# A change to a kernel

A Trainium2 kernel in Tile. Each change is traced through the code before it is run; then its result is given, and at the end why.

## The inputs

The reference program's inputs, by name, type and shape:

~~~text
x: float32 [8, 256, 256]
ctx_2048: float32 [8, 256, 512]
itok_Bx1_68_817: int32 [8, 1]
mask_BxS2_fk1: float32 [8, 256]
mask_BxS2_ik0: int32 [8, 256]
mask_BxS2_if0: int32 [8, 256]
L0_attn_wq_w: float32 [256, 256]
L0_attn_wk_w: float32 [256, 256]
L0_attn_wv_w: float32 [256, 256]
L0_attn_q_norm_w: float32 [256]
L0_attn_k_norm_w: float32 [256]
L0_attn_alpha_w: float32 [1, 16384]
L0_attn_theta_w: float32 [1, 16384]
L0_attn_eta_w: float32 [1, 16384]
L0_attn_mem_w0: float32 [512, 256]
L0_attn_mem_w1: float32 [256, 512]
L0_attn_mem_ln_w: float32 [256]
L0_xattn_W_src: float32 [512, 512]
L0_xattn_b_src: float32 [512]
L0_xattn_W_tgt: float32 [256, 256]
L0_xattn_b_tgt: float32 [256]
L0_xattn_W_out: float32 [256, 512]
L0_xattn_b_out: float32 [256]
L0_ffn_Wg: float32 [8, 256, 256]
L0_ffn_Wu: float32 [8, 256, 256]
L0_ffn_Wd: float32 [8, 256, 256]
L0_ffn_Wr: float32 [256, 8]
L0_ffn_temperature: float32 [1]
L1_attn_W_toP: float32 [256, 128]
L1_attn_W_U: float32 [256, 128, 4]
L1_attn_W_F: float32 [256, 128]
L1_attn_W_V: float32 [128, 4]
L1_attn_W_lam: float32 [128, 64]
L1_attn_B_mat: float32 [128, 64]
L1_attn_C_mat: float32 [64, 128]
L1_attn_W_fromP: float32 [128, 256]
L1_xattn_b: float32 [256]
L1_ffn_router_w: float32 [32, 256]
L1_ffn_router_bias: float32 [32]
L1_ffn_gate_w: float32 [32, 128, 256]
L1_ffn_up_w: float32 [32, 128, 256]
L1_ffn_down_w: float32 [32, 256, 128]
L1_ffn_sgate_w: float32 [512, 256]
L1_ffn_sup_w: float32 [512, 256]
L1_ffn_sdown_w: float32 [256, 512]
L2_attn_Wq: float32 [256, 256]
L2_attn_Wk: float32 [256, 256]
L2_attn_Wv: float32 [256, 256]
L2_attn_Wo: float32 [256, 256]
L2_attn_ln_w: float32 [256]
L2_attn_ln_b: float32 [256]
L2_xattn_b: float32 [1]
L2_ffn_w_gate: int32 [768, 256]
L2_ffn_w_up: int32 [768, 256]
L2_ffn_w_down: int32 [256, 768]
L3_attn_Wq: float32 [256, 256]
L3_attn_bq: float32 [256]
L3_attn_Wk: float32 [256, 256]
L3_attn_bk: float32 [256]
L3_attn_Wv: float32 [256, 256]
L3_attn_bv: float32 [256]
L3_attn_Wo: float32 [256, 256]
L3_attn_bo: float32 [256]
L3_attn_Wq_lsr: float32 [16, 16, 32]
L3_attn_Wk_lsr: float32 [16, 16, 32]
L3_xattn_W_in: float32 [256, 256]
L3_xattn_b_in: float32 [256]
L3_xattn_g_res: float32 [256]
L3_xattn_g_init: float32 [512]
L3_ffn_w1: float32 [256, 1024]
L3_ffn_b1: float32 [1024]
L3_ffn_w2: float32 [1024, 256]
L3_ffn_b2: float32 [256]
~~~

## The kernel

This version passes the check below. Parts that the changes do not touch are left out, as marked.

~~~python
import math
from contextlib import ExitStack
import numpy as np
import concourse.bass as bass
import concourse.tile as tile
from concourse import mybir
from concourse._compat import with_exitstack
from concourse.masks import make_identity
F32 = mybir.dt.float32
I32 = mybir.dt.int32
BF16 = mybir.dt.bfloat16
FP16 = mybir.dt.float16
# ... lines 13 to 15 left out
AX = mybir.AxisListType
PSUM = bass.MemoryType.PSUM
P = 128
B, S, D = 8, 256, 256
N = B * S
NT = N // P
# ... lines 22 to 24 left out
BIG = 1.0e30
C_COS, C_SIN, C_DECAY, C_CAUSAL, C_IOTA, C_PIDX, C_HEADS, C_ONE17, C_BEFORE, C_END = (
# ... lines 27 to 47 left out
class Decoder:
    def __init__(self, ctx, tc, dram, out):
# ... lines 50 to 52 left out
        self.const = pool("const", 1)
# ... lines 54 to 56 left out
        self.in_order = [InOrder(tc, e) for e in (nc.tensor, nc.vector, nc.scalar, nc.gpsimd)]
        self.flip = 0
        self.side = "left"
        self.pinned, self.next, self.ready = False, None, None
        self.x = []
        for b in range(B):
            xb = self.res.tile([P, 2, D], F32, tag=f"x{b}", name=f"x{b}")
            nc.sync.dma_start(xb, dram["x"][b].rearrange("(h p) d -> p h d", p=P))
            self.x.append(xb)
        self.xn = self.res.tile([P, NT, D], F32, tag="xn", name="xn")
        self.xnT = self.res.tile([P, 2, N], F32, tag="xnT", name="xnT")
        self.ident = self.const.tile([P, P], F32, tag="ident", name="ident")
        make_identity(nc, self.ident)
        self.ones = self.filled("ones", [P, P], 1.0)
        self.minus = self.filled("minus", [P, 2], -0.5)
        self.eps5 = self.filled("eps5", [P, 1], 1e-5)
# ... lines 73 to 81 stand in the diff
        return t
    def weights(self, src, dtype=F32):
        n = src.shape[1]
        t = self.ring.tile([P, SLOT], dtype, tag="w", name="w")
        self.nc.sync.dma_start(t[:, :n], src)
        return t
    def slot(self):
        return self.ring.tile([P, SLOT], F32, tag="w", name="w")
    def row(self, name, pool, dtype=F32):
        shape = [P, self.dram[name].shape[1]]
        t = pool.tile(shape, dtype, tag=f"row_{name}", name=f"row_{name}", bufs=1)
        self.nc.scalar.dma_start(t, self.dram[name].to_broadcast(shape))
        return t
    def plain(self, name, pool):
        src = self.dram[name]
        t = pool.tile(list(src.shape), F32, tag=f"in_{name}", name=f"in_{name}", bufs=1)
        self.nc.scalar.dma_start(t, src)
        return t
    def banks(self, tc, name):
        ctx = ExitStack()
        pool = lambda n, bufs: ctx.enter_context(
            tc.tile_pool(name=f"{name}_{n}", bufs=bufs, space=PSUM, reuse_waits="tile")
        )
        heads = name in ("l0_xattn", "l1_xattn", "l2_xattn", "l3_attn")
        self.ps_t = pool("t", 1 if heads else 2)
        self.ps_m = pool("m", 6 if heads or name == "l2_attn" else 3 if name == "l0_attn" else 4)
        self.ps_a = pool("a", 1)
        self.ps_g = pool("g", 1)
        return ctx
    def turned(self, *shape):
        flat = self.ps_t.tile([P, 512], F32, tag="tp", name="tp")[:, : math.prod(shape)]
        axes = " ".join("abc"[: len(shape)])
        sizes = dict(zip("abc", shape))
        return flat.rearrange(f"p ({axes}) -> p {axes}", **sizes)
    def bank(self, *shape):
        return self.ps_m.tile([P, *shape], F32, tag="mm", name="mm")
    def mm(self, out, *pairs):
        for i, (lhsT, rhs) in enumerate(pairs):
            self.pe(self.nc.tensor.matmul(out, lhsT=lhsT, rhs=rhs, start=i == 0, stop=i == len(pairs) - 1))
    def pe(self, ins):
# ... lines 122 to 132 stand in the diff
    def transposed(self, dst, srcs):
        for g in range(0, len(srcs), 4):
            part = srcs[g : g + 4]
            ps = self.ps_t.tile([P, 512], F32, tag="tp", name="tp")
            for i, src in enumerate(part):
                self.pe(self.nc.tensor.transpose(ps[:, i * P : (i + 1) * P], src, self.ident))
            self.evac(dst[:, g * P : (g + len(part)) * P], ps[:, : len(part) * P])
# ... lines 140 to 148 stand in the diff
    def follow(self, kind):
        self.ready, self.next = self.next, self.new_norm(kind)
    def new_norm(self, kind):
        mv = self.small.tile([P, NT, 2], F32, tag="mv", name="mv", bufs=2)
        return kind, mv, self.small.tile([P, NT], F32, tag="rstd", name="rstd", bufs=2)
    def following(self, b, bank=None, norm=None):
        (scale, eps, whole), mv, rstd = norm or self.next
        ts = slice(2 * b, 2 * b + 2)
        def measure(h):
            _, vector, _, _ = self.engines()
            stats = self.small.tile([P, 6], F32, tag="stats", name="stats")
            vector.bn_stats(stats, self.x[b][:, h, :])
            vector.bn_aggr(mv[:, 2 * b + h, :], stats)
        def root():
            _, _, _, gpsimd = self.engines()
            gpsimd.tensor_scalar(rstd[:, ts], mv[:, ts, 1], scale, eps, op0=ALU.mult, op1=ALU.add)
            gpsimd.tensor_tensor(rstd[:, ts], rstd[:, ts], self.minus, ALU.pow)
        def centre():
            _, vector, _, _ = self.engines()
# ... lines 168 to 172 left out
        def turn():
            tensor, _, scalar, _ = self.engines()
            tp = bank(4, P) if bank else self.turned(4, P)
            for i in range(4):
                k, t = i // 2, i % 2
                tensor.transpose(tp[:, i, :], self.xn[:, 2 * b + t, k * P : (k + 1) * P], self.ident)
# ... lines 179 to 181 left out
    def normed(self, blk):
        both = [self.following(b) for b in (2 * blk, 2 * blk + 1)]
        for n in range(4):
            for steps in both:
                steps[n]()
        yield
        for steps in both:
# ... lines 189 to 193 left out
    def wides(self, name, bufs, dh, ones=()):
        R = 32 if dh == 16 else 64
# ... lines 196 to 203 left out
    def groups(self, *parts):
        ps = self.turned(len(parts), S)
        for i, (dst, wide, g) in enumerate(parts):
            flat = wide.rearrange("p t h r -> p t (h r)")
            for t in range(2):
                self.pe(self.nc.tensor.transpose(
                    ps[:, i, t * P : (t + 1) * P], flat[:, t, g * P : (g + 1) * P], self.ident
                ))
        for i, (dst, wide, g) in enumerate(parts):
            self.nc.scalar.copy(dst, ps[:, i, :])
    def attend(self, pool, nh, dh, prepare, finish, scale=1.0, causal=False, beside=None, behind=None):
        nc = self.nc
        R = 32 if dh == 16 else 64
        hp = P // R
        halves = hp == 4
        lag = 10 if halves else 5
        total = B * nh
        n3 = 384 if causal else 512
        todo = {}
        at = lambda slot, fn: todo.setdefault(slot, []).append(fn)
        state, banks, ps, live_p, sums = {}, {}, {}, {}, {}
        qTs = {}
# ... lines 226 to 235 stand in the diff
            q, kT, v = state[n // nh]
            if t == 0:
                ps[n] = self.bank(512)
            r, g = rows(n, dh + 1)
# ... lines 240 to 246 stand in the diff
                return
            q = state[n // nh][0]
# ... lines 249 to 258 stand in the diff
                    to, bank.rearrange("p (t s) -> p t s", t=2), axis=AX.X, op=ALU.max, negate=True
                ))
        def weigh(m, k):
            if not 0 <= m < total:
                return
            q, kT, v = state[m // nh]
            if k == 0:
                ps[m, 1] = self.bank(512)
            r, g = rows(m, dh + 2)
# ... lines 268 to 283 stand in the diff
            acc = self.ps_a.tile([P, 512], F32, tag="acc", name="acc")[:, :S]
            for k in range(2):
                w = n3 - 256 if k else 256
                for i in range(hp):
                    r, g = rows(G * hp + i, R)
                    self.pe(nc.tensor.matmul(
                        acc[r, S - w :], lhsT=v[:, k, (G * hp + i) % nh, :],
                        rhs=live_p[G * hp + i][:, 256 * k : 256 * k + w], start=k == 0, stop=k == 1,
                    ))
            for i in range(hp):
                del live_p[G * hp + i]
            oT = pool.tile([P, S], F32, tag="oT4", name="oT4")
            nc.scalar.copy(oT, acc)
            sums[G] = oT
        def divide(G):
            b, g = G * hp // nh, G % 4
            oT = sums.pop(G)
            if g == 0:
                sums["o", b] = pool.tile([P, 2, D], F32, tag="o", name="o")
            o = sums["o", b]
            pt = self.bank(2, hp, R)
            flat = pt.rearrange("p t h r -> p t (h r)")
            for t in range(2):
                self.pe(nc.tensor.transpose(flat[:, t, :], oT[:, t * P : (t + 1) * P], self.ident))
            rden = self.small.tile([P, 2, hp], F32, tag="rden", name="rden")
            self.dve(nc.vector.reciprocal(rden, pt[:, :, :, dh]))
            self.dve(nc.vector.tensor_tensor(
                o[:, :, g * hp * dh : (g + 1) * hp * dh].rearrange("p t (h d) -> p t h d", d=dh),
                pt[:, :, :, :dh], rden.unsqueeze(3).to_broadcast([P, 2, hp, dh]), ALU.mult,
            ))
            if g == 3:
                done = finish(b, sums.pop(("o", b)), lambda wait, fn: at(now[0] + wait, fn))
                for wait, fn in zip((0, 2, 3, 6, 8) if halves else (0, 1, 1, 3, 4), self.following(b)):
                    at(now[0] + done + wait, fn)
                if behind:
                    last = now[0] + done + wait
                    behind(b, lambda wait, fn: at(last + wait, fn))
        def turn(*Gs):
            parts = []
            for i, G in enumerate(Gs):
                if 0 <= G < total // hp:
                    if i == 0:
                        qTs[G] = pool.tile([P, S], F32, tag="qT", name="qT", bufs=8)
                    parts.append((qTs[G], state[G * hp // nh][0], G % 4))
            if parts:
                self.groups(*parts)
        def ready(b, value):
            state[b] = value
        for b in range(B):
            for before, fn in prepare(b):
                at(b * nh - before, lambda b=b, fn=fn: ready(b, fn()))
            for wait, fn in beside(b) if beside else ():
                at(b * nh + wait, fn)
        count = total // hp
# ... lines 338 to 349 stand in the diff
            m = n - lag
            if halves:
                score(n, 0), weigh(m, 0), score(n - 1, 1), weigh(m - 1, 1)
                peak(n - 1), exponentials(m - 1)
            else:
                score(n, 0), weigh(m, 0), score(n, 1), weigh(m, 1)
                peak(n), exponentials(m)
            for fn in todo.pop(n, ()):
                fn()
            now[0] += 1
        self.pinned = False
    def features(self, oT, o):
        self.transposed(
            oT.rearrange("p k s -> p (k s)"),
            [o[:, t, k * P : (k + 1) * P] for k in range(2) for t in range(2)],
        )
    def top_k(self, pool, s, e, k):
# ... lines 367 to 370 left out
        seg, above, same, count = (pool.tile([P, NT, e], F32, tag=f"tk{i}", name=f"tk{i}") for i in range(4))
        nc.vector.memset(seg, 1.0)
        nc.vector.memset(seg[:, :, 0:1], 0.0)
        least = v8[:, :, k - 1 : k].to_broadcast([P, NT, e])
# ... lines 375 to 377 left out
        nc.vector.tensor_reduce(room, above, axis=AX.X, op=ALU.add)
        nc.vector.tensor_scalar(room, room, -1.0, float(k), op0=ALU.mult, op1=ALU.add)
        flat = lambda a: a.rearrange("p t e -> p (t e)")
        nc.vector.tensor_tensor_scan(flat(count), flat(seg), flat(same), 0.0, op0=ALU.mult, op1=ALU.add)
        nc.vector.tensor_tensor(count, count, room.unsqueeze(2).to_broadcast([P, NT, e]), ALU.is_le)
        nc.vector.tensor_tensor(same, same, count, ALU.mult)
        nc.vector.tensor_tensor(above, above, same, ALU.add)
        return above
    def normalise(self, pool, w, least):
# ... lines 387 to 389 left out
        nc.vector.tensor_reduce(total, w, axis=AX.X, op=ALU.add)
        nc.vector.tensor_scalar_max(total, total, least)
        nc.vector.reciprocal(total, total)
        nc.vector.tensor_tensor(w, w, total.unsqueeze(2).to_broadcast([P, NT, e]), ALU.mult)
    def experts(self, pool, units, weight=None, behind=None):
        for _ in self.expert_steps(pool, units, weight, behind):
            pass
    def expert_steps(self, pool, units, weight=None, behind=None):
# ... lines 398 to 420 left out
        for blk in range(4):
            cols = bass.ts(blk, 512)
            for i, (gate, up, _) in enumerate(units):
                g, u = self.bank(512), self.bank(512)
                self.mm(g, *[(gate[:, k, :], self.xnT[:, k, cols]) for k in range(2)])
                self.mm(u, *[(up[:, k, :], self.xnT[:, k, cols]) for k in range(2)])
# ... lines 427 to 437 left out
    def l0_attn(self):
        nc, tc, dram = self.nc, self.tc, self.dram
        tensor, vector, scalar, gpsimd = self.in_order
        pool = lambda n: tc.tile_pool(name=f"l0a{n}", bufs=n, reuse_waits="tile")
        with pool(1) as one, pool(3) as few, ExitStack() as training:
            two = training.enter_context(pool(2))
# ... lines 444 to 447 left out
            twice = lambda tag, *shape: two.tile([P, *shape], F32, tag=tag, name=tag)
# ... lines 449 to 462 left out
            gpsimd.tensor_tensor(own, self.ident[:, :64], self.ident[:, 64:], ALU.add)
# ... lines 464 to 473 left out
            def inverse_root(dst, src, scale, eps):
                gpsimd.tensor_scalar(dst, src, scale, eps, op0=ALU.mult, op1=ALU.add)
# ... lines 476 to 478 left out
            for n in range(B + 1):
# ... lines 480 to 486 left out
                if n > 0:
# ... lines 488 to 495 left out
                    for i in range(4):
                        k, t = i // 2, i % 2
                        tensor.transpose(tp[:, i, :], self.xn[:, 2 * b + t, k * P : (k + 1) * P], self.ident)
# ... lines 499 to 510 left out
            def keys(c):
                kv, ss = new("kv", 4, 512), small("ss", 4)
                for i in range(4):
# ... lines 514 to 517 left out
                    if i > 0:
                        scalar.activation(self.junk[:, :D], kv[:, i - 1, :D], AF.Square, accum_out=ss[:, i - 1 : i])
                    yield
                scalar.activation(self.junk[:, :D], kv[:, 3, :D], AF.Square, accum_out=ss[:, 3:4])
# ... lines 522 to 533 left out
                for k in range(2):
                    tp = bank(4, P)
                    for i in range(4):
                        tensor.transpose(tp[:, i, :], kk[:, i, k * P : (k + 1) * P], self.ident)
# ... lines 538 to 542 left out
            def gate(b):
                ps = bank(6, 64)
                for t in range(2):
                    cols = slice(b * S + t * P, b * S + (t + 1) * P)
                    product(
                        ps[:, 3 * t : 3 * t + 3, :].rearrange("p i s -> p (i s)"),
                        *[(self.xnT[:, k, cols], gates[:, k, :]) for k in range(2)],
                    )
                one_of = twice("one_of", 6, 64)
                vector.tensor_tensor(one_of, ps, own.unsqueeze(1).to_broadcast([P, 6, 64]), ALU.mult)
                vector.tensor_reduce(
                    dots[:, :, b, :].rearrange("p i h -> p h i"), one_of.rearrange("p (h i) s -> p h i s", i=3),
                    axis=AX.X, op=ALU.add,
# ... lines 556 to 568 left out
            for q in range(2):
                for j in range(2):
                    part = slice(64 * j, 64 * j + 64)
# ... lines 572 to 575 left out
                vector.tensor_reduce(
                    ab[:, :, :, q], sums[:, q, 1:3].rearrange("p i b h -> p i h b"), axis=AX.X, op=ALU.add
                )
            vector.tensor_scalar_mul(theta, theta, 0.01 * 2.0 / (B * 64 * D))
            scalar.activation(ab, ab, AF.Sigmoid, scale=1.0 / B)
            vector.tensor_scalar(beta, ab[:, 0], -1.0, 1.0, op0=ALU.mult, op1=ALU.add)
            eta = ab[:, 1]
            def queries(ts):
# ... lines 584 to 592 left out
                for u in ts[::4]:
                    ss, rs = small("ss", 4), small("rs", 4)
                    for i in range(4):
                        scalar.activation(self.junk[:, :D], self.xn[:, u + i, :], AF.Square, accum_out=ss[:, i : i + 1])
# ... lines 597 to 602 left out
                    for k in range(2):
                        tp = bank(4, P)
                        for i in range(4):
                            tensor.transpose(tp[:, i, :], self.xn[:, u + i, k * P : (k + 1) * P], self.ident)
# ... lines 607 to 610 left out
            void = new("void", D)
            def chunk(c):
# ... lines 613 to 623 left out
                dw0 = [self.ps_t.tile([P, 512], F32, tag="tp", name="tp") for _ in range(2)]
# ... lines 625 to 627 left out
                def turn(i):
                    tp = bank(4, P)
                    for j in range(4):
                        tensor.transpose(tp[:, j, :], h[:, i, j * P : (j + 1) * P], self.ident)
# ... lines 632 to 636 left out
                def leave(i):
# ... lines 638 to 641 left out
                    scalar.activation(self.junk[:, :D], y[:, i, :], AF.Square, accum_out=col(ss, i))
                    inverse_root(col(r, i), col(ss, i), 1.0 / D, 1e-6)
                    gpsimd.tensor_tensor(col(a, i), col(r, i), rate(i), ALU.mult)
                def error(i):
# ... lines 646 to 649 left out
                    vector.tensor_tensor_reduce(
                        out=void, in0=e[:, i, :], in1=u, scale=1.0, scalar=0.0,
                        op0=ALU.mult, op1=ALU.add, accum_out=col(m, i),
# ... lines 653 to 655 left out
                    scalar.activation(zm[i], z[:, i, :], AF.Identity, scale=col(mb, i))
# ... lines 657 to 663 left out
                def back(i):
                    tp = bank(2, P)
                    for k in range(2):
                        tensor.transpose(tp[:, k, :], dy[:, i, k * P : (k + 1) * P], self.ident)
# ... lines 668 to 674 left out
                def through(i):
# ... lines 676 to 681 left out
                    tensor.matmul(gln, lhsT=rate(i).to_broadcast([P, P]), rhs=ez.pop(i), start=i == 0, stop=i == 3)
# ... lines 683 to 689 left out
                for n in range(10):
# ... lines 691 to 693 left out
                    if n == 4:
                        for k in range(2):
                            scalar.activation(s0[:, k, :], s0[:, k, :], AF.Identity, scale=at(eta))
                    if n == 5:
                        for g in (slice(0, 2), slice(2, 4)):
                            scalar.activation(s1[:, g, :], s1[:, g, :], AF.Identity, scale=at(eta))
# ... lines 700 to 707 left out
                scalar.activation(h[:, :2, :], dw1.rearrange("p (a j) d -> p a (j d)", a=2), AF.Square, accum_out=col(sq, 2))
                scalar.copy(dln, gln)
                scalar.activation(self.junk[:, :D], dln, AF.Square, scale=float(P) ** -0.5, accum_out=col(sq, 3))
                for k in range(2):
                    scalar.activation(h[:, 2 + k, :], dw0[k], AF.Square, accum_out=col(sq, k))
# ... lines 713 to 715 left out
                vector.tensor_reduce(clip, tot, axis=AX.X, op=ALU.add)
# ... lines 717 to 723 left out
                for g in (slice(0, 2), slice(2, 4)):
# ... lines 725 to 732 left out
                for g in (slice(0, 2), slice(2, 4)):
# ... lines 734 to 736 left out
                for k in range(2):
                    tp = bank(4, P)
                    for j in range(4):
                        tensor.transpose(tp[:, j, :], w1T[:, j, k * P : (k + 1) * P], self.ident)
# ... lines 741 to 744 left out
            for c in range(4):
# ... lines 746 to 757 left out
                fill = made[c + 2] if c < 2 else asked[c - 2]
                next(fill)
                next(train)
                for n in range(3):
                    next(fill)
                left = train
            training.close()
            self.pinned = "all"
            hTs, steps, later = {}, {}, {}
# ... lines 767 to 772 left out
            def answer(blk, i):
# ... lines 774 to 776 left out
                scalar.activation(self.junk[:, :D], ps, AF.Square, accum_out=ss)
                inverse_root(r, ss, 1.0 / D, 1e-6)
                return ps, r
            def add(n, t, ps, r):
# ... lines 781 to 788 left out
                if t % 2 == 1:
                    for wait, step in enumerate(steps[t // 2][3:]):
                        later[n + 1 + wait] = step
            waiting = []
            for blk in range(6):
                for j in range(4):
# ... lines 795 to 801 left out
                    if n in later:
                        later.pop(n)()
                    if len(waiting) > (blk < 5):
                        add(n, *waiting.pop(0))
            self.pinned = False
    def l0_xattn(self, pool):
# ... lines 808 to 814 left out
        nc.vector.tensor_scalar(gone, mcol, 0.0, -BIG, op0=ALU.is_equal, op1=ALU.mult)
# ... lines 816 to 818 left out
        two = lambda a: a.unsqueeze(1).to_broadcast([P, 2, a.shape[1]])
        heads = lambda a: a.rearrange("p (h d) -> p h d", d=32)
        gpsimd = self.in_order[3]
        def prepare(b):
            q, k, v = qs[b % 3], ks[b % 2], vs[b % 3]
            live = {}
            def load():
                live["cT"] = cT = self.first.tile([P, 4, S], F32, tag="cT", name="cT")
                nc.sync.dma_start(cT, k_of(dram["ctxT"], 4)[:, :, b * S : (b + 1) * S])
                gpsimd.tensor_tensor(self.x[b], self.x[b], two(bout), ALU.add)
            def project(t):
                m = slice(2 * b + t, 2 * b + t + 1)
# ... lines 831 to 837 left out
                for dst, src in ((k, skv[:, :D]), (v, skv[:, D:])):
                    gpsimd.tensor_scalar_mul(dst[:, t, :, :32], heads(src), mcol[:, m])
                gpsimd.tensor_copy(k[:, t, :, 32], gone[:, m].to_broadcast([P, 8]))
# ... lines 841 to 843 left out
                gpsimd.tensor_scalar_mul(q[:, t, :, :32], heads(sq), mcol[:, m])
# ... lines 845 to 853 left out
        def finish(b, o, later):
            xT = self.xnT[:, :, b * S : (b + 1) * S]
            oT = pool.tile([P, 2, S], F32, tag="oT", name="oT")
            def out():
                po = self.bank(2, D)
                for t in range(2):
                    ts = slice(t * P, (t + 1) * P)
# ... lines 861 to 865 left out
            later(2, lambda: self.features(oT, o))
            later(3, out)
            return 4
        self.attend(pool, 8, 32, prepare, finish, 1.0 / math.sqrt(32))
    def l0_ffn(self, pool):
        nc, dram = self.nc, self.dram
        E = 8
# ... lines 873 to 882 left out
        nc.vector.tensor_scalar(zone, inh, GOLDEN_LOWER, None, op0=ALU.is_ge)
# ... lines 884 to 888 left out
        nc.scalar.activation(w, dist, AF.Exp, scale=-1.0 / 0.1)
        nc.scalar.activation(fb, dist, AF.Exp, scale=-1.0 / 0.3)
        nc.vector.tensor_tensor(w, w, zone, ALU.mult)
        none = pool.tile([P, NT], F32, tag="none", name="none")
        nc.vector.tensor_reduce(none, w, axis=AX.X, op=ALU.add)
# ... lines 894 to 897 left out
        noneb = none.unsqueeze(2).to_broadcast([P, NT, E])
# ... lines 899 to 902 left out
        for e in range(E):
# ... lines 904 to 906 left out
            for i in range(2):
                cols = slice(i * P, (i + 1) * P)
                units.append((gate[:, :, cols], up[:, :, cols], down[:, i, :]))
            self.experts(pool, units, w[:, :, e : e + 1], self.l1_attn(pool) if e == E - 1 else None)
    def l1_attn(self, pool):
        nc, dram = self.nc, self.dram
        after = self.new_norm(self.asking(16))
# ... lines 914 to 920 left out
        for k in range(2):
            nc.vector.tensor_tensor(wu[:, k], wu[:, k], wv, ALU.mult)
            nc.vector.tensor_reduce(weff[:, k, :], wu[:, k], axis=AX.X, op=ALU.add)
        nc.vector.tensor_tensor(weff, weff, wp, ALU.add)
        def block(blk):
# ... lines 926 to 938 left out
            for j in range(2):
                js, cols = slice(64 * j, 64 * j + 64), slice(j * S, (j + 1) * S)
                self.mm(pl[js, 0, :], (wlam, fT[:, cols]))
                self.mm(pl[js, 1, :], (bmat, tT[:, cols]))
# ... lines 943 to 947 left out
            for j in range(2):
                js, cols = slice(64 * j, 64 * j + 64), slice(j * S, (j + 1) * S)
                pc = self.bank(S)
                self.mm(pc, (cmat[js, :], st[js, :]))
                nc.vector.tensor_tensor(tT[:, cols], tT[:, cols], pc, ALU.add)
# ... lines 953 to 960 left out
        return block
    def memory(self, pool, dh, mask):
        nc, dram = self.nc, self.dram
        R = 32 if dh == 16 else 64
        _, mv, rstd = self.ready
        qs = self.wides("q", 3, dh, [dh])
        def prepare(b):
            q = qs[b % 3]
            def start():
                kT = self.first.tile([P, 4, S], F32, tag="kT", name="kT", bufs=3)
                nc.sync.dma_start(kT, k_of(dram[f"ctxK{dh}"], 4)[:, :, b * S : (b + 1) * S])
                for j in range(P // R):
                    at = R * j + dh
                    nc.sync.dma_start(kT[at : at + 1], mask[b : b + 1].unsqueeze(1).to_broadcast([1, 4, S]))
                v = self.first.tile([P, 2, 256 // dh, R], F32, tag="v", name="v", bufs=3)
                nc.sync.dma_start(v, dram[f"ctxV{dh}"][b].rearrange("(t p) (h r) -> p t h r", p=P, r=R))
                for t in range(2):
                    xt = self.x[b][:, t, :].rearrange("p (h d) -> p h d", d=dh)
                    c = slice(2 * b + t, 2 * b + t + 1)
# ... lines 980 to 984 left out
        def finish(b, o, later):
# ... lines 986 to 988 left out
    def l1_xattn(self, pool):
        nc, dram = self.nc, self.dram
        bias = pool.tile([B, S], F32, tag="bias", name="bias", bufs=1)
        nc.scalar.dma_start(bias, dram["l1x_b"].to_broadcast([B, S]))
# ... lines 993 to 996 left out
        mask = pool.tile([B, S], F32, tag="mask", name="mask", bufs=1)
        nc.vector.tensor_scalar(
            mask, self.cst[:B, C_IOTA : C_IOTA + S], lens, -1.0e12, op0=ALU.is_ge, op1=ALU.mult
        )
        nc.vector.tensor_tensor(mask, mask, bias, ALU.add)
        self.memory(pool, 16, mask)
    def l1_ffn(self, pool):
        nc, tc, dram = self.nc, self.tc, self.dram
        E, K = 32, 4
# ... lines 1006 to 1019 left out
        for c in range(8):
            cols = slice(c * 3072, (c + 1) * 3072)
            tc.keep_in_program_order(nc.sync.dma_start(wall[:, cols], dram["l1f_w"][:, cols]))
# ... lines 1023 to 1028 left out
        with tc.tile_pool(name="l1f_route", bufs=1, reuse_waits="tile") as route:
            self.pinned = True
# ... lines 1031 to 1035 left out
            for _ in steps:
                pass
            self.pinned = False
        with tc.tile_pool(name="l1f_tiles", bufs=3, reuse_waits="tile") as inner:
            self.tiles_of_experts(inner, tiles, wall, token, who, xd, yd)
        for _ in work:
            pass
        self.results = yd, place, w4
    def expert_results(self, pool, b):
        _, vector, _, gpsimd = self.in_order
# ... lines 1046 to 1058 left out
    def gather(self, dst, src, rows, engine=None):
        (engine or self.nc.gpsimd).indirect_dma_start(
            out=dst, out_offset=None, in_=src, in_offset=bass.IndirectOffsetOnAxis(ap=rows, axis=0)
        )
    def route(self, pool, place, token, who, w4):
        nc, dram = self.nc, self.dram
        E, K, T = 32, 4, token.shape[1]
# ... lines 1066 to 1073 left out
        over_e = lambda a: a.unsqueeze(2).to_broadcast([P, NT, E])
        nc.vector.tensor_tensor(w, lg, br.unsqueeze(1).to_broadcast([P, NT, E]), ALU.add)
        nc.vector.tensor_reduce(mx, w, axis=AX.X, op=ALU.max)
        nc.vector.tensor_tensor(w, w, over_e(mx), ALU.subtract)
        nc.scalar.activation(w, w, AF.Exp)
# ... lines 1079 to 1082 left out
        rank, count = self.turned(NT, E), self.turned(NT, E)
        self.mm(flat(rank), (self.cst[:, C_BEFORE : C_BEFORE + P], flat(top)))
        self.mm(flat(count), (self.ones, flat(top)))
# ... lines 1086 to 1090 left out
        nc.vector.tensor_copy(num, count.rearrange("p t e -> p e t"))
# ... lines 1092 to 1099 left out
        nc.vector.tensor_tensor(num, num, many.unsqueeze(2).to_broadcast([P, E, NT]), ALU.add)
# ... lines 1101 to 1112 left out
        iota = self.cst[:, C_IOTA : C_IOTA + S]
        mine = new("mine", NT)
        self.in_order[1].tensor_scalar(
            mine, iota[:, :NT], float(P), self.cst[:, C_PIDX : C_PIDX + 1], op0=ALU.mult, op1=ALU.add
# ... lines 1117 to 1119 left out
        self.in_order[1].tensor_copy(iota16, iota[:, :P])
# ... lines 1121 to 1142 left out
        nc.vector.tensor_scalar(many, end, self.cst[:, C_PIDX : C_PIDX + 1], None, op0=ALU.is_le)
        nc.vector.tensor_reduce(e1, many, axis=AX.X, op=ALU.add)
        nc.vector.tensor_scalar(e1, e1, float(E - 1), 768.0, op0=ALU.min, op1=ALU.mult)
        pe = self.turned(P)
        self.pe(nc.tensor.transpose(pe[:1, :], e1, self.ident))
# ... lines 1148 to 1150 left out
        for k in range(K):
            same = pool.tile([P, NT, E], F32, tag="same", name="same", bufs=1)
            nc.vector.tensor_tensor(same, at, best[:, :, k : k + 1].to_broadcast([P, NT, E]), ALU.is_equal)
            nc.gpsimd.tensor_tensor(same, same, w, ALU.mult)
            nc.vector.tensor_reduce(w4[:, :, k], same, axis=AX.X, op=ALU.add)
    def tiles_of_experts(self, pool, tiles, wall, token, who, xd, yd):
        nc = self.nc
        G = 8
        live = {}
        value = {}
        def turn(i):
# ... lines 1162 to 1164 left out
            for k in range(2):
                self.pe(nc.tensor.transpose(ps[:, k, :], xg[:, k * P : (k + 1) * P], self.ident))
# ... lines 1167 to 1169 left out
        def widen(i):
            if i % G == 0:
                _, got = nc.values_load_multi_w_load_instructions(
                    who[:, i : i + G], engines=[mybir.EngineType.PE], min_val=0, max_val=31 * 768,
# ... lines 1174 to 1184 left out
        def flip(i):
            ps = self.turned(P)
            self.pe(nc.tensor.transpose(ps, live[i], self.ident))
# ... lines 1188 to 1196 left out
        self.pinned = True
        for n in range(tiles + 3):
            for late, part in enumerate((turn, widen, flip, narrow)):
                if 0 <= n - late < tiles:
                    part(n - late)
        self.pinned = False
    def scales(self, vector, blocks, largest):
# ... lines 1204 to 1206 left out
        vector.tensor_reduce(s, blocks, axis=AX.X, op=ALU.max, apply_absolute_value=True)
# ... lines 1208 to 1210 left out
    def e4m3(self, pool, vector, scalar, dst, src):
# ... lines 1212 to 1215 left out
        for j in range(nb):
            scalar.activation(y[:, j, :], src[:, j, :], AF.Identity, scale=r[:, j : j + 1])
# ... lines 1218 to 1224 left out
        for j in range(nb):
            scalar.activation(dst[:, j, :], y[:, j, :], AF.Identity, scale=s[:, j : j + 1])
        yield
    def l2_attn(self, pool):
# ... lines 1229 to 1233 left out
        self.pinned = "all"
# ... lines 1235 to 1238 left out
        self.pinned = False
    def rounded_weights(self, pool, wT):
        tensor, vector, scalar, _ = self.in_order
# ... lines 1242 to 1247 left out
        for k in range(2):
            for w in range(0, 4, 2):
                tp = self.ps_t.tile([P, 512], F32, tag="tp", name="tp")
                for j in range(4):
                    tensor.transpose(tp[:, j * P : (j + 1) * P], r4[:, w + j // 2, j % 2, k * P : (k + 1) * P], self.ident)
                yield
                scalar.copy(wT[:, k * 1024 + w * D : k * 1024 + (w + 2) * D], tp)
    def rounded_attention(self, pool, b, wk, lnw, lnb, root):
        tensor, vector, scalar, gpsimd = self.in_order
# ... lines 1257 to 1269 left out
        def turned(src):
            tp = self.ps_t.tile([P, 4, P], F32, tag="tp", name="tp")
            for i, block in enumerate(src):
                tensor.transpose(tp[:, i, :], block, self.ident)
# ... lines 1274 to 1279 left out
        half = lambda t: slice(t * P, (t + 1) * P)
# ... lines 1281 to 1308 left out
        pqk, pv, a, q8, scale = {}, {}, {}, {}, {}
# ... lines 1310 to 1314 left out
        def rotate(t):
            turn = lambda c: self.cst[:, c + t * P : c + (t + 1) * P].unsqueeze(1).to_broadcast([P, 4, P])
# ... lines 1317 to 1321 left out
            scale[t] = self.scales(vector, four(a[t]), 57344.0)
        def narrow(t):
            q8[t] = pool.tile([P, 4, P], FP8_E5M2, tag="q8", name="q8", bufs=3)
            for j in range(4):
                scalar.activation(
                    q8[t][:, j, :], four(a[t])[:, j, :], AF.Identity, scale=scale[t][1][:, j : j + 1], saturate=False
                )
        def widen(t):
            for j in range(4):
                scalar.activation(four(a[t])[:, j, :], q8[t][:, j, :], AF.Identity, scale=scale[t][0][:, j : j + 1])
# ... lines 1332 to 1358 left out
        vector.tensor_reduce(nm, ps, axis=AX.X, op=ALU.max)
# ... lines 1360 to 1362 left out
        for t in range(2):
            scalar.activation(
                p[:, t, :], ps[:, t, :], AF.Exp, bias=nm[:, t : t + 1], scale=1.0 / 16.0, accum_out=den[:, t : t + 1]
# ... lines 1366 to 1378 left out
        for t in range(2):
            scalar.activation(o[:, t, :], po[:, t, :], AF.Identity, scale=den[:, t : t + 1])
# ... lines 1381 to 1396 left out
    def l2_xattn(self, pool):
        nc, dram = self.nc, self.dram
        bias = pool.tile([B, 1], F32, tag="bias", name="bias", bufs=1)
        nc.scalar.dma_start(bias, dram["l2x_b"].to_broadcast([B, 1]))
        mi = pool.tile([B, S], I32, tag="mi", name="mi", bufs=1)
        nc.scalar.dma_start(mi, dram["mask_i"])
        mask = pool.tile([B, S], F32, tag="mask", name="mask", bufs=1)
        nc.vector.tensor_scalar(mask, mi, 1.0, BIG, op0=ALU.subtract, op1=ALU.mult)
        nc.vector.tensor_scalar(mask, mask, bias, None, op0=ALU.add)
        self.memory(pool, 32, mask)
    def l2_ffn(self, pool):
# ... lines 1408 to 1416 left out
        for i in range(6):
            cols = slice(i * P, (i + 1) * P)
            units.append((gate[:, :, cols], up[:, :, cols], down[:, i, :]))
        self.experts(pool, units, behind=self.normed)
    def l3_attn(self, pool):
# ... lines 1422 to 1428 left out
        bv, bo = self.row("l3a_bv", pool), self.row("l3a_bo", pool)
        bqv = pool.tile([P, 512], F32, tag="bqv", name="bqv", bufs=1)
        nc.gpsimd.tensor_copy(bqv[:, D:], bv)
        nc.vector.tensor_tensor(
            bkw, bkw, self.cst[:, C_ONE17 : C_ONE17 + 1].to_broadcast([P, 4]), ALU.add
# ... lines 1434 to 1438 left out
        for f in range(2):
            fs = slice(f * P, (f + 1) * P)
            self.mm(pa[:, f, :], (lsr[:, fs], lsr[:, D + f * P : D + (f + 1) * P]))
        heads = self.cst[:, C_HEADS : C_HEADS + P].unsqueeze(1).to_broadcast([P, 2, P])
        nc.vector.tensor_tensor(a, pa, heads, ALU.mult)
        nc.vector.tensor_copy(wide_bq, bq.unsqueeze(2).to_broadcast([P, 2, P]))
# ... lines 1445 to 1452 left out
        two = lambda r: r.unsqueeze(1).to_broadcast([P, 2, D])
        split = lambda r: r.rearrange("p (h d) -> p h d", d=16).unsqueeze(1).to_broadcast([P, 2, 16, 16])
        def prepare(b):
# ... lines 1456 to 1459 left out
                qv = self.bank(512)
                self.mm(qv, *[(xT[:, k, t * P : (t + 1) * P], wqv[:, k, :]) for k in range(2)])
                for dst, c in ((q, 0), (v, D)):
                    self.dve(nc.vector.tensor_tensor(
                        dst[:, t, :, :16], qv[:, c : c + D].rearrange("p (h d) -> p h d", d=16),
                        bqv[:, c : c + D].rearrange("p (h d) -> p h d", d=16), ALU.add,
                    ))
            def keys(j):
                if j == 0:
                    live["kT"] = pool.tile([P, 4, S], F32, tag="kT", name="kT", bufs=3)
                kT = live["kT"]
                pk = self.bank(2, S)
                for i in range(2):
                    g = 2 * j + i
                    self.mm(pk[:, i, :], *[(wk[:, k, g * P : (g + 1) * P], xT[:, k, :]) for k in range(2)])
                for i in range(2):
# ... lines 1476 to 1482 stand in the diff
            ]
        def finish(b, o, later):
            oT = pool.tile([P, 2, S], F32, tag="oT", name="oT")
            def out():
                po = self.bank(2, D)
                for t in range(2):
                    self.mm(po[:, t, :], *[(oT[:, k, t * P : (t + 1) * P], wo[:, k, :]) for k in range(2)])
                self.add_to_x(b, None, po)
# ... lines 1491 to 1496 stand in the diff
        nc, dram = self.nc, self.dram
        after = self.new_norm(self.plain_norm)
        one_of = lambda tag, shape, dtype=F32: pool.tile(shape, dtype, tag=tag, name=tag, bufs=1)
        win = one_of("win", [P, 2, D])
        nc.sync.dma_start(win, k_of(dram["l3x_w"], 2))
        gcol = self.plain("l3x_gcol", pool)
        for k in range(2):
            nc.vector.tensor_scalar_mul(win[:, k, :], win[:, k, :], gcol[:, k : k + 1])
        brow = self.row("l3x_brow", pool)
        logp = np.float32(-0.001)
        dt = np.float32(-np.log(-np.expm1(logp)))
        ginit = self.row("l3x_ginit", pool)
        nc.vector.tensor_scalar(
            ginit, ginit, float(np.float32(1.0) / dt), float(dt * np.exp(logp)), op0=ALU.mult, op1=ALU.mult
        )
        li, lf, end = one_of("li", [B, S], I32), one_of("lf", [B, S]), one_of("end", [B, S])
        nc.scalar.dma_start(li, dram["patch_lens"])
        ones16, one = one_of("ones16", [P, P], FP16), one_of("one", [P, S])
        nc.vector.memset(ones16, 1.0)
        nc.vector.memset(one, 1.0)
        nc.vector.tensor_copy(lf, li)
        nc.vector.tensor_tensor_scan(end, one[:B, :], lf, -1.0, op0=ALU.mult, op1=ALU.add)
        nc.vector.tensor_scalar(lf, end, 0.0, float(S), op0=ALU.is_lt, op1=ALU.mult)
        nc.vector.tensor_tensor(end, end, lf, ALU.add)
        idx = one_of("idx", [P, 2, B])
        pi = self.bank(2, B)
        for k in range(2):
            nc.tensor.transpose(pi[:, k, :], end[:, k * P : (k + 1) * P], self.ident[:B, :B])
        nc.vector.tensor_copy(idx, pi)
        iota = self.cst[:, C_IOTA : C_IOTA + S]
# ... lines 1527 to 1533 stand in the diff
                live["ctx"] = ctx = new("ctx", 2, 512)
                live["ss"] = ss = self.small.tile([P, 2], F32, tag="css", name="css")
                nc.sync.dma_start(ctx, dram["ctx"][b].rearrange("(h p) d -> p h d", p=P))
                for t in range(2):
                    scalar.activation(self.junk, ctx[:, t, :], AF.Square, accum_out=ss[:, t : t + 1])
                gpsimd.tensor_scalar(ss, ss, 1.0 / 512, 1e-5, op0=ALU.mult, op1=ALU.add)
                gpsimd.tensor_tensor(ss, ss, self.minus, ALU.pow)
            def scaled():
                live["u"] = u = new("u", 2, D)
                for t in range(2):
                    vector.scalar_tensor_tensor(
                        u[:, t, :], live["ctx"][:, t, :D], live["ss"][:, t : t + 1], ginit, op0=ALU.mult, op1=ALU.mult
                    )
            def smoothed():
                pd, u = self.bank(2, D), live["u"]
                for t in range(2):
                    self.mm(pd[:, t, :], *[(decay[:, s, t * P : (t + 1) * P], u[:, s, :]) for s in range(t + 1)])
                deps[b] = new("dep", 2, D, bufs=3)
                vector.tensor_tensor(deps[b], pd, brow.unsqueeze(1).to_broadcast([P, 2, D]), ALU.add)
# ... lines 1553 to 1559 left out
            def placed():
# ... lines 1561 to 1565 left out
                for k in range(2):
                    vector.tensor_scalar(
                        hit[:, k, :], plug, self.cst[:, C_PIDX + k : C_PIDX + k + 1], None, op0=ALU.is_equal
                    )
            return (0, squares), (4, scaled), (5, ending), (6, smoothed), (7, counted), (8, placed)
        def behind(b, later):
            def product():
                po = self.bank(2, D)
                hit, dep = hits.pop(b), deps.pop(b)
                for t in range(2):
                    ts = slice(t * P, (t + 1) * P)
# ... lines 1577 to 1582 left out
            later(2, product)
            for wait, fn in zip((4, 6, 7, 10, 12), self.following(b, norm=after)):
                later(wait, fn)
            if b == B - 1:
                later(12, lambda: setattr(self, "next", after))
        return beside, behind
    def l3_ffn(self, pool):
# ... lines 1590 to 1594 left out
        for b in range(B):
            nc.gpsimd.tensor_tensor(self.x[b], self.x[b], b2.unsqueeze(1).to_broadcast([P, 2, D]), ALU.add)
# ... lines 1597 to 1645 left out
def consts():
# ... lines 1647 to 1655 left out
    above = np.where(np.arange(P)[None, :] > np.arange(P)[:, None], -BIG, 0.0)
    c[:, C_CAUSAL : C_CAUSAL + S] = np.concatenate([above, above.T], axis=1)
# ... lines 1658 to 1664 left out
def laid_out(i):
    cat = lambda *parts: np.concatenate(parts, axis=1)
    T = lambda a: np.swapaxes(a, -1, -2)
# ... lines 1668 to 1686 left out
    cols = lambda *vs: np.concatenate([v.reshape(-1, P).T for v in vs], axis=1)
    rows = lambda *vs: np.concatenate(vs)[None, :]
    l1 = "L1_ffn_"
    both = lambda g, u: np.concatenate([T(g).reshape(-1, 2, P, g.shape[-2]), T(u).reshape(-1, 2, P, g.shape[-2])], axis=3)
    l1f = np.concatenate(
        [
            both(i[l1 + "gate_w"], i[l1 + "up_w"]).transpose(2, 0, 1, 3).reshape(P, 32, 512),
            i[l1 + "down_w"].transpose(2, 0, 1),
        ],
        axis=2,
    ).reshape(P, -1)
    l1s = []
    for j in range(4):
        s = slice(j * P, (j + 1) * P)
        l1s.append(cat(pk(i[l1 + "sgate_w"][s].T), pk(i[l1 + "sup_w"][s].T), i[l1 + "sdown_w"][:, s].T))
    out = {
# ... lines 1703 to 1725 left out
        "l0x_mask": cols(i["mask_BxS2_fk1"].reshape(-1)),
# ... lines 1727 to 1748 left out
        "l3a_bq": cols(i["L3_attn_bq"]),
        "l3a_bkw": cols(bk.reshape(-1)),
# ... lines 1751 to 1753 left out
        "l3x_gcol": cols(i["L3_xattn_g_res"]),
# ... lines 1755 to 1758 left out
        "l3f_b1": cols(i["L3_ffn_b1"]),
# ... lines 1760 to 1776 left out
~~~

## The check

Each version is built for the chip and then run in the instruction-level simulator with its race detector on. The run must end, and the outputs must be finite and agree with the reference within bounds. A version can fail by a data race, a semaphore race, a deadlock, NaN or inf, wrong values, a read of memory that it has not written, or a refusal by the build. The simulator fills memory that was never written with NaN and refuses most reads of bytes that still belong to an earlier tile. Tile gives a tile its slot at its first write; tiles of one tag take their slots in the order in which the code first writes them, while other ready work may be reordered; a deadlock over slots is found when the kernel is built. The race detector takes semaphore waits and drains, with what follows from them, as order. Queue order serves between TensorE's matmuls and transposes, except in the row-tile case below; on another engine it does not order a compute instruction's write after an earlier compute instruction's read, whatever the distance. It also counts as data races, when nothing orders them, two engines on one PSUM bank and 32-partition quadrant, reads included; two matmuls from different row tiles of one tiling mode into one bank and quadrant; and two Pool instructions in which different Q7 cores both read or both write the same 16 partitions, the cores being counted from each operand's start partition. A wait on an engine's compute instruction covers its earlier compute instructions. Most reads of SBUF or PSUM bytes last written under another tensor's name are refused, padding included.

## Change 1, to the kernel above

~~~diff
--- before.py
+++ after.py
@@ -73,9 +73,6 @@
         self.junk = self.const.tile([P, 512], F32, tag="junk", name="junk")
         self.cst = self.const.tile([P, C_END], F32, tag="cst", name="cst")
         nc.scalar.dma_start(self.cst, dram["consts"])
-        self.tri = self.const.tile([P, 3, P], BF16, tag="tri", name="tri")
-        nc.gpsimd.tensor_copy(self.tri[:, 0, :], self.ident)
-        nc.gpsimd.tensor_copy(self.tri[:, 1:3, :].rearrange("p a s -> p (a s)"), self.cst[:, C_CAUSAL : C_CAUSAL + S])
     def filled(self, name, shape, value):
         t = self.const.tile(shape, F32, tag=name, name=name)
         self.nc.vector.memset(t, value)
@@ -122,11 +119,11 @@
         if self.pinned:
             self.tc.keep_in_program_order(ins)
     def dve(self, ins):
-        if self.pinned in ("both", "all"):
+        if self.pinned in ("both", "heads", "all"):
             self.tc.keep_in_program_order(ins)
     def evac(self, dst, src):
         self.flip ^= 1
-        if self.flip and self.pinned != "both":
+        if self.flip and self.pinned not in ("both", "heads"):
             self.nc.vector.tensor_copy(dst, src)
         else:
             self.nc.scalar.copy(dst, src)
@@ -140,9 +137,9 @@
     def tile_of(self, t):
         return self.x[t // 2][:, t % 2, :]
     def engines(self):
-        nc, ordered = self.nc, {"all": 4, "both": 2, True: 1, False: 0}[self.pinned]
+        nc, ordered = self.nc, {"all": "PVSG", "heads": "PVG", "both": "PV", True: "P", False: ""}[self.pinned]
         free = nc.tensor, nc.vector, nc.scalar, nc.gpsimd
-        return (*self.in_order[:ordered], *free[ordered:])
+        return tuple(o if e in ordered else f for e, o, f in zip("PVSG", self.in_order, free))
     plain_norm = 1.0, 1e-5, True
     def asking(self, dh):
         return float(dh), dh * 1e-5, False
@@ -226,10 +223,6 @@
         def rows(n, k):
             h = n % nh
             return slice(R * (h % hp), R * (h % hp) + k), h // hp
-        def masked(bank, cols, which):
-            out = bank.rearrange("p (x s) -> p x s", s=P)[:, 0 : cols // P + 1 : cols // P, :]
-            mask = self.tri[:, which : which + 1, :].to_broadcast([P, 2, P])
-            self.pe(nc.tensor.matmul(out, lhsT=self.tri[:, 0, :], rhs=mask, start=False, stop=True))
         def score(n, t):
             if not 0 <= n < total:
                 return
@@ -240,7 +233,7 @@
             w = P if causal and t == 0 else S
             self.pe(nc.tensor.matmul(
                 ps[n][:, S * t : S * t + w], lhsT=qTs[n // hp][r, t * P : (t + 1) * P], rhs=kT[r, g, :w],
-                start=t == 0 or not causal, stop=not causal,
+                start=True, stop=True,
             ))
         def peak(n):
             if not 0 <= n < total:
@@ -249,10 +242,10 @@
             to = q[:, :, n % nh, dh + 1]
             bank = ps.pop(n)
             if causal:
-                masked(bank, 384, 1)
-                for t, cols in ((0, slice(0, P)), (1, slice(S, 512))):
-                    self.dve(nc.vector.tensor_reduce(
-                        to[:, t : t + 1], bank[:, cols], axis=AX.X, op=ALU.max, negate=True
+                for t, w in ((0, P), (1, S)):
+                    self.dve(nc.vector.tensor_tensor_reduce(
+                        out=self.void[:, :w], in0=bank[:, S * t : S * t + w], in1=self.later[:, S - w :], scale=-1.0,
+                        scalar=BIG, op0=ALU.add, op1=ALU.min, accum_out=to[:, t : t + 1],
                     ))
             else:
                 self.dve(nc.vector.tensor_reduce(
@@ -268,16 +261,20 @@
             w = n3 - 256 if k else 256
             self.pe(nc.tensor.matmul(
                 ps[m, 1][:, 256 * k : 256 * k + w], lhsT=kT[r, g, k * P : (k + 1) * P],
-                rhs=qTs[m // hp][r, S - w :], start=k == 0 or not causal, stop=not causal,
+                rhs=qTs[m // hp][r, S - w :], start=True, stop=True,
             ))
         def exponentials(m):
             if not 0 <= m < total:
                 return
             bank = ps.pop((m, 1))
+            p = pool.tile([P, n3], F32, tag="p", name="p", bufs=(13 if causal else 9) if halves else 5)
+            nc.scalar.activation(p, bank[:, :n3], AF.Exp, scale=scale)
             if causal:
-                masked(bank, 256, 2)
-            p = pool.tile([P, n3], F32, tag="p", name="p", bufs=9 if halves else 5)
-            nc.scalar.activation(p, bank[:, :n3], AF.Exp, scale=scale)
+                block = p.rearrange("p (x s) -> p x s", s=P)[:, 0:3:2, :]
+                self.engines()[3].affine_select(
+                    out=block, in_=block, pattern=[[0, 2], [1, P]], compare_op=ALU.is_ge, fill=0.0, base=0,
+                    channel_multiplier=-1,
+                )
             live_p[m] = p
         def blend(G):
             v = state[G * hp // nh][2]
@@ -338,12 +335,12 @@
         for G in range(-6, count + 6):
             def together(G=G):
                 turn(G + 2, G - 1)
-                if 0 <= G - 4 < count:
-                    divide(G - 4)
-                if 0 <= G - 3 < count:
-                    blend(G - 3)
+                if 0 <= G - 4 - causal < count:
+                    divide(G - 4 - causal)
+                if 0 <= G - 3 - causal < count:
+                    blend(G - 3 - causal)
             at(G * hp + hp - 1, together)
-        self.pinned = "both"
+        self.pinned = "heads" if causal else "both"
         now = [min(todo)]
         while todo or now[0] <= total + lag + 1:
             n = now[0]
@@ -1476,7 +1473,7 @@
                     g = 2 * j + i
                     nc.scalar.activation(kT[:, g, :], pk[:, i, :], AF.Identity, bias=bkw[:, g : g + 1])
                 if j == 0:
-                    nc.gpsimd.tensor_tensor(self.x[b], self.x[b], two(bo), ALU.add)
+                    self.engines()[3].tensor_tensor(self.x[b], self.x[b], two(bo), ALU.add)
                 return q, kT, v
             return [
                 (15, lambda: project(0)), (13, lambda: project(1)), (11, lambda: keys(0)), (9, lambda: keys(1))
@@ -1491,6 +1488,10 @@
             later(2, lambda: self.features(oT, o))
             later(4, out)
             return 6
+        self.void = pool.tile([P, S], F32, tag="void", name="void", bufs=1)
+        self.later = pool.tile([P, S], F32, tag="later", name="later", bufs=1)
+        nc.vector.memset(self.later[:, :P], 0.0)
+        nc.vector.tensor_copy(self.later[:, P:], self.cst[:, C_CAUSAL : C_CAUSAL + P])
         beside, behind = self.l3_xattn(pool)
         self.attend(pool, 16, 16, prepare, finish, 1.0 / math.sqrt(32.0), True, beside, behind)
     def l3_xattn(self, pool):
@@ -1527,7 +1528,8 @@
         decay = k_of(self.cst[:, C_DECAY : C_DECAY + 2 * S], 2)
         deps, hits = {}, {}
         def beside(b):
-            _, vector, scalar, gpsimd = self.in_order[0], self.in_order[1], nc.scalar, nc.gpsimd
+            _, vector, _, gpsimd = self.in_order
+            scalar = nc.scalar
             new = lambda tag, *shape, **kw: pool.tile([P, *shape], kw.pop("dtype", F32), tag=tag, name=tag, **kw)
             live = {}
             def squares():
~~~

### Trace

1. The diff, hunk by hunk.
- `__init__`: `self.tri` (BF16, const pool) and its two GpSimd copies go.
- `dve`, `evac`, `engines`: new mode `"heads"`, which orders TensorE, VectorE and GpSimd and leaves ScalarE free.
- `masked` goes, with its accumulating mask matmul into the `mm` banks.
- `score`: `start=True, stop=True` on both matmuls into `ps[n]`.
- `peak`: the causal maximum becomes `tensor_tensor_reduce`, reading the bank and `self.later`, writing `self.void` and `to[:, t : t + 1]`.
- `weigh`: `start=True, stop=True` into `ps[m, 1]`.
- `exponentials`: tag `p` has 13 slots when causal; Exp runs on the unmasked bank; GpSimd `affine_select` then zeroes part of `p` in place.
- `together`: `blend` and `divide` run one group later when causal.
- `keys`, `beside`: GpSimd work goes through `in_order[3]`.
- `l3_attn`: new SBUF tiles `void` and `later`, each `[P, S]` F32.

2. Modes. The old `{"all": 4, "both": 2, True: 1, False: 0}` maps to `"PVSG"`, `"PV"`, `"P"`, `""`, the same prefixes. Only `l3_attn` passes `causal=True` in the printed calls: nh = 16, dh = 16, R = 32, hp = 4, lag = 10, total = 128, n3 = 384, count = 32. For the other callers the old flags `t == 0 or not causal` were already True.

3. PSUM flags. `score(n, 0)` writes columns 0:128, `score(n, 1)` columns 256:512. Does the second `start=True` harm the first result? The Trainium skill, "PSUM — Partial Sum Buffer", says that `first_mm` clears the written-bits of the bank, not the data. With `masked` gone nothing accumulates into these banks. `weigh` writes 0:256 and 256:384, and Exp reads `bank[:, :384]`, all written. Removed with `masked`: only TensorE instructions between score and reader; the readers still depend on the matmuls through the tile.

4. `later` and `peak`. `memset` writes columns 0:128 with 0.0, `tensor_copy` writes 128:256 from `cst[:, C_CAUSAL : C_CAUSAL + P]`, which is `above`: -BIG where column > row. Both are traced before `attend`. For t = 0, w = 128: in0 is `bank[:, 0:128]`, in1 is `later[:, 128:256]`; partition is the query, column the key, so future keys get -BIG. For t = 1, w = 256: in0 is `bank[:, 256:512]`, in1 is all of `later`; keys 0:128 are free, keys 128:256 triangular. With `scale=-1.0`, `op1=ALU.min` and seed BIG the result is min(-(s + mask)) = -max over allowed keys, as `negate=True` gave. One input is in PSUM, one in SBUF, which is legal. `void` is only written, and only by VectorE.

5. `affine_select`. `block` is sub-blocks 0 and 2 of `p`: columns 0:128 (keys 0:128, queries 0:128) and 256:384 (keys 128:256, queries 128:256). Partition is the key, column the query. The value is `-partition + 0·x + s`; `is_ge` keeps s >= partition, the allowed entries, and fills 0.0 elsewhere. Operand is SBUF, 128 partitions from 0, so each Q7 core has its own 16. `blend` reads `live_p` after this write, a tracked dependency. The denominator comes through column `dh` of `v`, so zeroed entries drop out of it.

6. Can Exp overflow before the mask? `weigh` contracts dh + 2 = 18 rows, the last carrying the negated maximum over allowed keys only. For a future key the argument is (s - max_allowed)/sqrt(32), which can be positive. Before the change -BIG was added first, giving 0. fp32 exp overflows near 88.7, so s - max_allowed must exceed about 502. The input values and lines 1434 to 1458 that shape the queries are partly left out; the size cannot be formed. A select replaces the value, so even an inf would not reach `blend`, though it would count as inf on the way. The suspicion stays open with small weight.

7. Slots of `p`. At step n, `exponentials(m - 1)` writes `p[n - 11]`, before `todo.pop(n)`. `together(G)` runs at 4G + 3 and calls `blend(G - 4)`, so `blend(G')` runs at 4G' + 19.
- G' = 0: step 19, written are `p[0..8]`, 9 live.
- G' = 15: step 79, `p[68]` just written, oldest live `p[60]`, 9 live.
- G' = 31: step 143, `p[124..127]` live.
Nine fit into 13. Against the passing code: `blend(G')` at 4G' + 15, 5 live, 9 slots; both keep four spare. With 13 slots `p[13]` at step 24 needs the slot of `p[0]`, whose reader is issued at step 19.

8. Loop reach. `range(-6, 38)` covers `divide(G - 5)` for 31 at G = 36, step 147, and `blend(31)` at G = 35. `while todo or ...` runs until `todo` is empty, so later `finish` work is issued. `causal` as a bool subtracts 1 or 0.

9. Tiles that live four steps longer. `v` of batch b is last read by `blend(4b + 3)` at 16b + 31. In `l3_attn`, `project(0)` of batch b' writes `v` at 16b' - 15. With three buffers b' = b + 3 writes at 16b + 33, after the read. With two, b' = b + 2 would write at 16b + 17, which already precedes the old read at 16b + 27, so two are excluded by the passing order. The allocation of `vs` there is left out. `qT` and `kT` are read by `score` and `weigh`, whose steps do not move. The gap from `blend` to `divide` stays 4 steps, so `oT4` keeps its lifetime; `o` shifts as a whole.

10. `dep`, bufs 3. `smoothed` writes `deps[b]` at 16b + 6. `divide(4b + 3)` runs at 4(4b + 8) + 3 = 16b + 35; done = 6, last wait = 8, last = 16b + 49; `product` at 16b + 51. `deps[b + 3]` is written at 16b + 54, three steps after. `hit` is filled at 16b + 8, so `hits[b + 3]` at 16b + 56; its allocation lines are left out, and the old read at 16b + 47 already lay past `hits[b + 2]` at 16b + 40. `xnT` of batch b is rewritten by `following` later than before, and read by `product` in unchanged relative order.

11. Ordered GpSimd. Can the pinned order close a cycle? `affine_select` waits for Exp on ScalarE, which waits for `weigh`, issued earlier. `root` waits for `measure`, issued earlier. `squares` waits on ScalarE Square. Every printed dependency, slots included (steps 7, 9, 10), points back in program order. The add of `bo` into `self.x[b]` at 16b - 11 works in place on 128 partitions from 0, beside `affine_select` on another tile.

12. Space. `p` grows by 4 × 384 × 4 = 6144 bytes, `void` and `later` add 2 × 1024; `tri` frees 768. Net about 7.4 KB per partition in `l3_attn`. The pool sizes are left out, so no total can be formed. PSUM use is unchanged.

13. Weighing. No printed line gives a certain fault. Possible ones, in order met: a build refusal for SBUF space or for the forms of `affine_select` and `tensor_tensor_reduce` with a min reduction, on which the Trainium skill does not say; then an inf from the unmasked Exp. The riskiest new access is the in-place `affine_select` on `p`, closed by `pattern=[[0, 2], [1, P]]` with `channel_multiplier=-1` matching the key-by-query layout, and by 13 slots for 9 live tiles. The version is expected to pass.

Verdict before the run: it passes the check (chance of passing: 72 in 100).

### Result

The version produced NaN or inf.

~~~text
NonfiniteError: dt.float32@mm_15552_set:[[512, 128], [1, 384]]_acted has 501 nonfinite elements, 1.019287109375%
~~~

## Trying a fix

Step 6 found this. In the message, `[[512, 128], [1, 384]]` is `bank[:, :n3]` of tag `mm`, `_acted` the Exp on it; 501 of 128 × 384 = 49152 elements is 1.019287109375%. A repair must bound future-key arguments before Exp; `affine_select` comes too late.

~~~diff
--- before.py
+++ after.py
@@ -268,4 +268,7 @@
                 return
             bank = ps.pop((m, 1))
+            if causal:
+                mixed = bank.rearrange("p (x s) -> p x s", s=P)[:, 0:3:2, :]
+                self.dve(nc.vector.tensor_scalar(mixed, mixed, 256.0, None, op0=ALU.min))
             p = pool.tile([P, n3], F32, tag="p", name="p", bufs=(13 if causal else 9) if halves else 5)
             nc.scalar.activation(p, bank[:, :n3], AF.Exp, scale=scale)
~~~

The clamp covers the two blocks that hold future keys. With `scale` 1/sqrt(32), Exp sees at most 45.3 there, far below 88.7; allowed entries, near or below zero, stay unchanged, and `affine_select` still zeroes the rest. VectorE gains one ordered in-place PSUM instruction, which waits only on `weigh`, issued earlier. No slot count or space changes. What remains is a fault hidden behind this one, in the select or the shifted lifetimes. Chance of passing: 83 in 100.

The patched version passed the check.

The run confirms that bounding the argument ahead of Exp removes the inf, and that select and shifted lifetimes pass; it was not run on a chip. It keeps the change, and the outputs need it only if the later select does not replace an inf; if the select does, the clamp only quiets the check, since the clamped entries are filled with 0.0 all the same. Exp now waits for one more VectorE instruction per pair of batch and head. "which waits only on `weigh`" is too narrow: pinned, the clamp also follows `peak(n - 1)` in VectorE's order. The cap of 256.0 was not tested against others.

## Why change 1 failed

The deciding rule comes from the message: the simulator stops at a non-finite activation result, whatever a later instruction would overwrite. Before the change `masked(bank, 256, 2)` protected the same Exp line by adding -BIG to the future keys in both blocks first.

On a chip `fill=0.0` would likely replace those entries before `blend`, so that only the checker objects; this is not run.

The trace in hindsight. Step 6 found the mechanism and then discounted it: "the size cannot be formed" and "The suspicion stays open with small weight". That small weight had no ground in the printed code. No printed line bounds the scores, the first queries have very few allowed keys (query 0 has one) against many future keys, and 2 × 8128 = 16256 entries are exposed for each of the 128 pairs of batch and head. Step 6 itself said that an inf "would count as inf on the way".

Step 13 then called the in-place `affine_select` the riskiest new access and concluded that "The version is expected to pass". The run refuted that conclusion, and the patched version passed with that select, its pattern and the 13 slots unchanged. The remark in step 6 that "A select replaces the value" was not tested on an inf, since the patched version lets none arise there. The counts in steps 7 to 10 and 12 recount correctly.

To carry over. When a mask moves from before Exp to after it while the subtracted maximum covers allowed keys only, look for a line that bounds the Exp argument at the masked positions. Without one, treat overflow in the Exp result as a live failure, since a later fill does not stop the simulator's non-finite check.
